# A change to a kernel

A Trainium2 kernel in Tile for eight cores. Each change is traced through the code before it is run; then its result is given, and at the end why.

## The inputs

From the reference program:

~~~python
kernel_name = 'mk_conv_preact_d2_conv_nhwc192_93ac73'
~~~

The reference program's inputs, by name, type and shape, before any split over the cores:

~~~text
x: bfloat16 [32, 56, 56, 192]
L0_conv_qkv_weight: bfloat16 [576, 192]
L0_conv_qkv_bias: bfloat16 [576]
L0_conv_proj_weight: bfloat16 [192, 192]
L0_conv_proj_bias: bfloat16 [192]
L0_conv_rel_bias_table: bfloat16 [169, 6]
L1_conv_Wv: bfloat16 [192, 192]
L1_conv_Wa: bfloat16 [192, 486]
L1_conv_ba: bfloat16 [486]
L1_conv_Wp: bfloat16 [192, 192]
L1_conv_bp: bfloat16 [192]
~~~

## The kernel

This version passes the check below. Parts that the changes do not touch are left out, as marked.

~~~python
from contextlib import nullcontext
import numpy as np
import ml_dtypes
import concourse.bass as bass
from concourse import mybir
from concourse.libnrt import PhysicalAddress
from concourse.replica_groups import get_dma_mask_from_physical
BF = mybir.dt.bfloat16
F32 = mybir.dt.float32
ALU = mybir.AluOpType
ACTF = mybir.ActivationFunctionType
AX = mybir.AxisListType
NIMG = 4
HW = 56
T = HW * HW
C = 192
SC = 32 ** -0.5
PIT = 60
PP = 58
def input_shard_spec():
    return {"x": (("core_a", "core_b", "hbm"), None, None, None)}
def _consts():
    bf = ml_dtypes.bfloat16
# ... lines 24 to 34 stand in the diff
    for p0 in (0, 64):
        pick[13 * (6 - r) + 6 - q, p0 + np.arange(49)] = 1
    c["pick"] = pick.astype(bf)
    rr = (r >= 4).astype(int)
    qq = (q >= 4).astype(int)
    def mask(row, col):
        reg = row * rr * 2 + col * qq
        return np.where(reg[:, None] != reg[None, :], -100.0, 0.0)
    def pair(a, b):
        out = np.zeros((128, 49), np.float32)
        out[0:49] = a
        out[64:113] = b
        return out
    mrow = np.stack([pair(mask(1, 0), mask(1, 0))] * 3 + [pair(mask(1, 0), mask(1, 1))], 1)
    mcol = pair(mask(0, 0), mask(0, 1))
    selm = np.zeros((128, 98), np.float32)
    selm[np.arange(49), np.arange(49)] = 1
    selm[64 + np.arange(49), 49 + np.arange(49)] = 1
    c["sel"] = selm.astype(bf)
    c["msk"] = np.concatenate([mrow.reshape(128, 196), mcol], 1).astype(bf)
    return c
def _ap(t, dims, off=0, p0=0):
    base = t.ap
    return bass.AP(t.tensor, t.offset + p0 * base[0][0] + off, dims)
def _compute(tc, ins, loc, nimg=NIMG, exchange=None):
    nc = tc.nc
    PE, DVE, ACT, POOL, SP = nc.tensor, nc.vector, nc.scalar, nc.gpsimd, nc.sync
    x = ins["x"].rearrange("b h w c -> b (h w) c")
    cs = {k: nc.inline_tensor(v, name="k_" + k) for k, v in _consts().items()}
    adram = nc.dram_tensor("adram", [nimg * 784, 1026], BF)
    with tc.sbuf_pool(name="res", bufs=1) as res, tc.sbuf_pool(name="w3", bufs=2) as w3:
        xT1 = res.tile([128, nimg, T], BF, name="xT1")
        xT2 = res.tile([128, nimg, T], BF, name="xT2")
        ident = res.tile([128, 128], BF, name="ident")
        gn = res.tile([128, 512], F32, name="gn")
        abd = [res.tile([128, 16, 756], BF, name=f"abd{i}") for i in range(2)]
        c0cm = tc.sbuf_pool(name="c0", bufs=1)
        c0 = c0cm.__enter__()
        wT1 = c0.tile([128, 576], BF, name="wT1")
        wT2 = c0.tile([128, 576], BF, name="wT2")
        pT1 = c0.tile([128, 192], BF, name="pT1")
        pT2 = c0.tile([128, 192], BF, name="pT2")
        pT1b = c0.tile([128, 128], BF, name="pT1b")
        pT2b = c0.tile([128, 128], BF, name="pT2b")
        sel = c0.tile([128, 98], BF, name="sel")
        msk = c0.tile([128, 245], BF, name="msk")
        pick = c0.tile([128, 128], BF, name="pick")
        tabs = c0.tile([128, 294], BF, name="tabs")
        bcol = c0.tile([128, 8], BF, name="bcol")
        wl = c0.tile([128, 486], BF, name="wl")
        wl2 = c0.tile([128, 486], BF, name="wl2")
        wa1 = res.tile([128, 486], BF, name="wa1")
        wa2 = res.tile([128, 486], BF, name="wa2")
        wv1 = res.tile([128, 192], BF, name="wv1")
        wv2 = res.tile([128, 192], BF, name="wv2")
        wp1 = res.tile([128, 192], BF, name="wp1")
        wp2 = res.tile([128, 192], BF, name="wp2")
        pbias = c0.tile([128, 2], F32, name="pbias")
        bias = res.tile([128, 6, 49], BF, name="bias")
        expB = res.tile([128, 6, 49], BF, name="expB")
        bqk = c0.tile([128, 4], F32, name="bqk")
        qb = ins["L0_conv_qkv_bias"]
        pb = ins["L0_conv_proj_bias"]
# ... lines 98 to 115 stand in the diff
            ACT.dma_start(out=tabs[0:85].rearrange("p (r e) -> p r e", r=7),
                          in_=bass.AP(tab.tensor, tab.offset, [[6, 85], [78, 7], [1, 42]]))
            ACT.dma_start(out=ident[:], in_=cs["ident"][:, :])
            ACT.dma_start(out=msk[:], in_=cs["msk"][:, :])
            ACT.dma_start(out=sel[:], in_=cs["sel"][:, :])
            def col(j, src, lo, n, p0=0):
                POOL.dma_start(out=bcol[p0:p0 + n, j:j + 1], in_=src[lo:lo + n].unsqueeze(1))
            for j in range(4):
                col(j, qb, 96 * j, 96)
            col(4, qb, 384, 128)
# ... lines 126 to 143 stand in the diff
            SP.dma_start(out=wp2[0:1], in_=ins["L1_conv_bp"][:].unsqueeze(0))
        def perms():
            def perm(dst, src, mul):
                DVE.tensor_scalar(out=dst.rearrange("p (q h) -> p q h", q=9),
                                  in0=src.rearrange("p (h q) -> p q h", q=9),
                                  scalar1=mul, scalar2=None, op0=ALU.mult)
            return [lambda: perm(wa1[:], wl[:], 0.25), lambda: perm(wa2[64:128], wl2[64:128], 0.25),
                    lambda: perm(wa2[0:1], wl2[0:1], 1.0)]
        mhalf = res.tile([128, 2, 1], F32, name="mhalf")
        pnames = {}
        def psp_name(psp):
            return pnames[id(psp)]
        def gn_pieces(stp, psp, src1, src2, res_, eps=1e-5, halves=True, inorder=False):
            st = stp.tile([128, 2, 7, 6], F32, name="bnst")
            ag = stp.tile([128, 2, 2], F32, name="bnag")
            out, hold = [], []
            def s1(k):
                DVE.bn_stats(out=st[:, 0, k, :], in_=src1[:, 448 * k:448 * k + 448])
            def s2(k):
                DVE.bn_stats(out=st[64:128, 1, k, :], in_=src2[64:128, 448 * k:448 * k + 448])
            def both(k):
                s1(k)
                s2(k)
# ... lines 167 to 180 left out
            def final1():
                ps = psp.tile([128, 512], F32, name=psp_name(psp))
                PE.matmul(ps[:, 0:2], gn[:, 0:128], ag[:, 0, :], start=True, stop=False)
                PE.matmul(ps[:, 0:2], gn[:, 128:256], ag[:, 1, :], start=False, stop=True)
                PE.matmul(ps[:, 2:4], gn[:, 256:384], ag[:, 0, :], start=True, stop=False)
                PE.matmul(ps[:, 2:4], gn[:, 384:512], ag[:, 1, :], start=False, stop=True)
                hold.append(ps)
            def final2():
                m2, ps = hold
                mv = stp.tile([128, 2, 2], F32, name="mv")
                DVE.tensor_copy(mv[:].rearrange("p a b -> p (a b)"), ps[:, 0:4])
# ... lines 192 to 194 left out
                POOL.tensor_tensor(out=m2[:], in0=mean, in1=mean, op=ALU.mult)
                POOL.tensor_tensor(out=vr[:], in0=mv[:, :, 1:2], in1=m2[:], op=ALU.subtract)
                POOL.tensor_scalar(out=vr[:], in0=vr[:], scalar1=0.0, scalar2=eps, op0=ALU.max, op1=ALU.add)
                POOL.tensor_tensor(out=y, in0=vr[:], in1=mhalf[:], op=ALU.pow)
                POOL.tensor_tensor(out=m2[:], in0=mean, in1=y, op=ALU.mult)
                POOL.tensor_scalar(out=sb[:, :, 1:2], in0=m2[:], scalar1=-1.0, scalar2=None, op0=ALU.mult)
# ... lines 201 to 212 left out
        def prep_stats(b, psp, halves=False):
            return gn_pieces(w3, psp, xT1[:, b, :], xT2[:, b, :], gn2[b], halves=halves)
        def prep_norm(b):
# ... lines 216 to 218 left out
            def norm(j, h):
                sb, xp, xt = r[0], (xp1, xp2)[j], (xT1, xT2)[j]
# ... lines 221 to 223 left out
            def pool(j, h, step):
                xp, pl, sl = ((xp1, pl1, slice(0, 128)), (xp2, pl2, slice(64, 128)))[j]
                t = ptmp[sl]
                if step == 0:
                    POOL.tensor_tensor(out=t, in0=xp[sl, 1 + 28 * h:29 + 28 * h:2, 2:58],
                                       in1=xp[sl, 2 + 28 * h:29 + 28 * h:2, 2:58], op=ALU.add)
                    return
                POOL.tensor_tensor(out=pl[sl, 392 * h:392 * h + 392].rearrange("p (i j) -> p i j", i=14),
# ... lines 232 to 236 left out
        def weights(b, g, psp):
            pl1, pl2 = pl1s[b % 2], pl2s[b % 2]
            hold = []
            def first():
# ... lines 241 to 243 left out
                PE.matmul(Lo, pl1[:, 112 * g:112 * g + 112], wa1[:], start=True, stop=False, skip_group_check=True)
                PE.matmul(Lo, pl2[:, 112 * g:112 * g + 112], wa2[:], start=False, stop=False, skip_group_check=True)
# ... lines 246 to 249 left out
            def second():
                L, nm = hold
                Lo = L[0:112, 0:486]
                PE.matmul(Lo, ident[0:112, 0:112], _ap(nm[:], [[54, 112], [0, 9], [1, 54]]), start=False, stop=True,
                          skip_group_check=True)
                e = w3.tile([128, 486], BF, name="e")
                ACT.activation(e[0:112], Lo, ACTF.Exp, scale=SC)
                hold.append(e)
                s4 = w3.tile([128, 216], F32, name="s4")
                POOL.tensor_tensor(out=s4[0:112], in0=e[0:112, 0:216], in1=e[0:112, 216:432], op=ALU.add)
                POOL.tensor_tensor(out=s4[0:112, 0:108], in0=s4[0:112, 0:108], in1=s4[0:112, 108:216], op=ALU.add)
                rs = w3.tile([128, 54], F32, name="rs")
                POOL.tensor_tensor(out=rs[0:112], in0=s4[0:112, 0:54], in1=s4[0:112, 54:108], op=ALU.add)
                POOL.tensor_tensor(out=rs[0:112], in0=rs[0:112], in1=e[0:112, 432:486], op=ALU.add)
                hold.append(rs)
            def third():
# ... lines 266 to 269 left out
                DVE.tensor_tensor(out=an[0:112].rearrange("p (q h) -> p q h", q=9),
                                   in0=e[0:112].rearrange("p (q h) -> p q h", q=9),
                                   in1=_ap(rb[:], [[54, 112], [0, 9], [1, 54]]), op=ALU.mult)
                r0 = b * 784 + 112 * g
                SP.dma_start(out=bass.AP(adram[:, :].tensor, r0 * 1026, [[1026, 112], [108, 9], [1, 54]]),
# ... lines 275 to 289 left out
        def abd_load(b, g0, g1):
            k = 2 if g0 == 4 else (b + (g0 == 2)) % 2
            A = abd[k]
            nt = 8 * (g1 - g0)
            for n in range(0, 14, 2):
                off = (b * 784 + 112 * g0 + n) * 1026
                src = bass.AP(adram[:, :].tensor, off, [[108, 18], [14 * 1026, nt], [1, 108]])
                SP.dma_start(out=A[9 * n:9 * n + 18, 0:nt, 54 * n:54 * n + 108], in_=src)
# ... lines 298 to 301 left out
        ENG = {mybir.EngineType.PE, mybir.EngineType.DVE, mybir.EngineType.Activation, mybir.EngineType.Pool}
        def layer0(safe):
            tag = "s" if safe else "f"
            with (
                tc.sbuf_pool(name="a1" + tag, bufs=1) as a1,
                tc.sbuf_pool(name="a2" + tag, bufs=2) as a2,
                tc.psum_pool(name="psA" + tag, bufs=1) as psA,
                tc.psum_pool(name="psO" + tag, bufs=2) as psO,
                tc.psum_pool(name="psM" + tag, bufs=3) as psM,
            ):
                NB = 2
                pnames[id(psO)] = "O"
                xns = [[a1.tile([128, T + 16], BF, name=f"xn{j}_{i}") for j in range(2)] for i in range(2)]
# ... lines 315 to 317 left out
                def gn_apply(b, inorder=False):
                    r = []
                    *stats, fin = gn_pieces(a2, psO, xT1[:, b, :], xT2[:, b, :], r, inorder=inorder)
                    xns_ = xns[b % 2]
                    ps_, is_ = T + 16, nimg * T
                    def norm(E, j, o, i):
                        sb = r[0]
                        if E is ACT:
                            ACT.activation(_ap(xns_[j][:], *o), _ap((xT1, xT2)[j][:, b, :], *i), ACTF.Identity,
                                           scale=sb[:, j, 0:1], bias=sb[:, j, 1:2])
                        else:
                            E.tensor_scalar(out=_ap(xns_[j][:], *o), in0=_ap((xT1, xT2)[j][:, b, :], *i),
# ... lines 330 to 347 left out
                    return stats, fin, wrap, [lambda Es=(ACT, POOL), wi=wi: row(wi, Es) for wi in range(8)]
                gn0 = gn_apply(0, True)
                for t in xns[0] + xns[1]:
                    DVE.memset(t[:, T:], 0.0)
                for t in qks:
                    DVE.memset(t[:, :, 392:408], 0.0)
                for t in vts:
                    DVE.memset(t[:, :, :, 32:33], 1.0)
                for t in Ps:
                    DVE.memset(t[:, 1176:1192], 1.0)
                if not safe:
                    load_first()
                    load_second()
                    bps = psM.tile([128, 512], F32, name="mm")
                    PE.matmul(bps[:, 0:294], pick[0:85], tabs[0:85], start=True, stop=True)
                    DVE.tensor_copy(bias[:].rearrange("p (j a) n -> p j a n", a=2),
                                    bps[:, 0:294].rearrange("p (n a j) -> p j a n", a=2, j=3))
                    ACT.activation(expB[:], bias[:], ACTF.Exp)
                    for f in gn0[0]:
                        f()
                    gn0[1][0]()
                    gn0[1][1]()
                    DVE.tensor_scalar(out=bqk[0:96, 0:2], in0=bcol[0:96, 0:2], scalar1=SC, scalar2=None, op0=ALU.mult)
                    DVE.tensor_copy(bqk[0:96, 2:4], bcol[0:96, 2:4])
                    gn0[1][2]()
# ... lines 373 to 381 stand in the diff
                        for t in range(28):
                            xr = a2.tile([128, 192], BF, name="xr")
# ... lines 384 to 390 stand in the diff
                    ps = psM.tile([128, 512], F32, name="mm")
                    for p0 in (0, 64):
                        for h in range(6):
                            PE.matmul(ps[p0:p0 + 49, 49 * h:49 * h + 49], bias[p0:p0 + 49, h, :],
                                      ident[p0:p0 + 49, p0:p0 + 49], start=True, stop=True)
                        DVE.tensor_copy(biasT[p0:p0 + 49], ps[p0:p0 + 49, 0:294].rearrange("p (h n) -> p h n", h=6))
                    for f in gn0[0] + list(gn0[1]):
                        f()
                def front_qk(ch, js):
                    b, wi = divmod(ch, 8)
                    xn1, xn2 = xns[b % 2]
# ... lines 402 to 411 stand in the diff
                    b, wi = divmod(ch, 8)
                    xn1, xn2 = xns[b % 2]
                    vt = vts[ch % 3]
                    ps = psM.tile([128, 512], F32, name="mm")
                    for k in range(2):
                        for par in range(2):
# ... lines 418 to 424 stand in the diff
                    wi = ch % 8
                    qk = qks[ch % NB]
                    first = True
                    for j in range(3):
                        st = True
                        if bia is not None:
                            PE.matmul(S[:, j, 0:392], ident[:], _ap(bia[:], [[294, 128], [49, 2], [0, 4], [1, 49]], 98 * j),
                                      start=True, stop=False, skip_group_check=True)
                            st = False
                        if wi == 7:
                            PE.matmul(S[:, j, 0:392], ident[:], _ap(msk[:], [[245, 128], [0, 2], [1, 196]]),
                                      start=st, stop=False, skip_group_check=True)
                        else:
                            o = S[:, j, 0:392].rearrange("p (a e) -> p a e", a=2)[:, :, 147:196]
                            PE.matmul(o, ident[:], _ap(msk[:], [[245, 128], [0, 2], [1, 49]], 196),
                                      start=st, stop=False, skip_group_check=True)
                    for pr in range(4):
                        for hh in range(2):
                            for r in range(3):
                                for par in range(2):
                                    c0 = 49 * (2 * pr + par)
                                    PE.matmul(S[64 * par:64 * par + 64, r, hh * 196 + pr * 49:hh * 196 + pr * 49 + 49],
                                              qk[32 * r:32 * r + 32, a + hh, c0:c0 + 64],
                                              qk[32 * r:32 * r + 32, c + hh, c0:c0 + 49],
                                              start=False, stop=True, skip_group_check=True)
                    if extra is not None:
                        for pr in range(4):
                            for hh in range(2):
                                for r in range(3):
                                    for par in range(2):
                                        sl = slice(64 * par, 64 * par + 49)
                                        i = (r * 2 + hh) * 4 + pr
                                        PE.matmul(S[64 * par:64 * par + 64, r, hh * 196 + pr * 49:hh * 196 + pr * 49 + 49],
                                                  _ap(extra[:], [[24, 49], [0, 64]], i, 64 * par), ident[sl, 64 * par:64 * par + 49],
                                                  start=False, stop=True, skip_group_check=True)
                def scores(ch):
# ... lines 461 to 471 left out
                    ACT.activation(P[:, 0:1176].rearrange("p (j e) -> p j e", j=3), S[:, :, 0:392], ACTF.Exp)
                    if not safe:
                        pv = P[:, 0:1176].rearrange("p (h k n) -> p h k n", h=6, k=4)
                        POOL.tensor_tensor(out=pv, in0=pv, in1=_ap(expB[:], [[294, 128], [49, 6], [0, 4], [1, 49]]), op=ALU.mult)
                ons, ots = {}, {}
                def av(ch):
                    P, vt = Ps[ch % NB], vts[ch % 3]
                    on = a2.tile([128, 4, 192], BF, name="on")
                    for hc in range(2):
                        O = psO.tile([128, 512], F32, name="O")
                        for k in range(2):
                            pr = 2 * hc + k
                            for h in range(6):
                                hh, r = divmod(h, 3)
                                for par in range(2):
                                    sl = slice(64 * par, 64 * par + 49)
                                    p0 = (r * 2 + hh) * 196 + pr * 49
                                    PE.matmul(O[64 * par:64 * par + 64, 198 * k + 33 * h:198 * k + 33 * h + 33],
                                              P[sl, p0:p0 + 64], vt[sl, pr, h, :], start=True, stop=True, skip_group_check=True)
                        Ov = O[:, 0:396].rearrange("p (e c) -> p e c", c=33)
                        z0 = 24 * ch + 12 * hc
                        DVE.reciprocal(out=zall[:, z0:z0 + 12], in_=Ov[:, :, 32])
                        DVE.tensor_tensor(out=on[:, 2 * hc:2 * hc + 2, :].rearrange("p k (h e) -> p (k h) e", h=6),
                                          in0=Ov[:, :, 0:32], in1=_ap(zall[:], [[NCH * 24, 128], [1, 12], [0, 32]], z0), op=ALU.mult)
                    ons[ch] = on
                def transp(ch):
                    on = ons.pop(ch)
                    ot = []
# ... lines 500 to 506 stand in the diff
                    ots[ch] = ot
                def proj(ch):
# ... lines 509 to 520 stand in the diff
                        for (ra, rb, u) in rows:
                            for (ca, cb, uc) in ((0, 53, 3), (53, 56, 0)):
                                d = img[:, u:u + rb - ra, uc:uc + cb - ca]
                                DVE.scalar_tensor_tensor(out=d, in0=pv[sl, ra:rb, ca:cb], scalar=pbias[sl, j:j + 1],
                                                         in1=d, op0=ALU.add, op1=ALU.add)
                plan = {}
                def put(ch, slot, f):
                    plan.setdefault((ch, slot), []).append(f)
                def work(ch, slot):
                    for f in plan.pop((ch, slot), []):
                        f()
                def put_stats(slots, stats, fin):
                    for (ch, slot), f in zip(slots, stats):
                        put(ch, slot, f)
                    ch = slots[-1][0] + (slots[-1][1] == "B")
                    put(ch, "A", fin[0])
                    put(ch + 1, "M", fin[1])
                    put(ch + 1, "A", fin[2])
                    put(ch + 2, "S", fin[3])
                AAB = lambda *chs: [(ch, k) for ch in chs for k in "AAB"]
                for wi in range(3, 8):
                    put(wi - 3, "B", gn0[3][wi])
                where = {1: [(-1, "B")] * 6 + AAB(0, 1) + [(2, "A")] * 2, 2: AAB(3, 4, 5, 6) + [(7, "A")] * 2,
                         3: AAB(8, 14) + [(15, "B"), (16, "B")] + AAB(17) + [(18, "A")] * 3}
                for b in range(1, nimg):
                    stats, fin, wrap, rows_ = gn_apply(b)
                    put_stats(where[b], stats, fin)
                    put(8 * b - 4, "B", rows_[0])
                    put(8 * b - 3, "B", lambda wrap=wrap: wrap((ACT, POOL)))
# ... lines 550 to 555 left out
                else:
                    for k, f in enumerate(clears()):
                        put((0, 0, 1, 1, 2, 2, 3, 3, 6, 6, 7, 7, 8, 8, 9, 9, 10)[k], "B", f)
                    for k, f in enumerate(perms()):
# ... lines 560 to 566 left out
                    for ch, (f, p0, p1) in zip((15, 15, 16, 16), prep_norm(0)):
                        put(ch, "A", f)
                        pools += [p0, p1]
                    for ch, f in zip((15, 16, 17, 18, 19, 20, 22, 23), pools):
                        put(ch, "B", f)
                    for ch, fs in zip((22, 23, 24, 25, 26, 27, 28), weights_all(0, psO)):
                        for c, k, f in zip((ch, ch, ch + 1), "MNA", fs):
# ... lines 574 to 576 left out
                def qkv(ch, js, hp):
                    if ch < NCH:
                        front_qk(ch, js)
# ... lines 580 to 613 left out
        def clears():
            def pads():
                for t in xp1s + xp2s:
                    POOL.memset(t[:, 0, :], 0.0)
                    POOL.memset(t[:, :, 0:2], 0.0)
            out = [pads]
            for t in pl2s:
                def f(t=t):
                    POOL.memset(t[0:64, :], 0.0)
                    POOL.memset(t[0:1, :], 1.0)
                out.append(f)
            az = [a[:].rearrange("p a b -> p (a b)").bitcast(F32) for a in abd[:2]]
            return out + [lambda a=a, k=k: POOL.memset(a[:, 864 * k:864 * k + 864], 0.0) for a in az for k in range(7)]
        def prefill():
            for b in range(nimg):
                for k in range(2):
                    SP.dma_start(out=adram[784 * b + 392 * k:784 * b + 392 * k + 392, :].flatten().rearrange("(p f) -> p f", p=112),
# ... lines 631 to 636 left out
        def ranges(k, hi, lo=[0]):
            z = zall[:, lo[0] if k else 0:hi]
            lo[0] = hi
            DVE.tensor_reduce(out=fr[:, 2 * k:2 * k + 1], in_=z, axis=AX.X, op=ALU.max)
            DVE.tensor_reduce(out=fr[:, 2 * k + 1:2 * k + 2], in_=z, axis=AX.X, op=ALU.min)
            if k == 0:
                DVE.memset(fone[:], 1.0)
                DVE.tensor_reduce(out=fr[:, 4:5], in_=bias[:], axis=AX.XY, op=ALU.max)
                DVE.tensor_reduce(out=fr[:, 5:6], in_=bias[:], axis=AX.XY, op=ALU.min)
        def flags(psp):
            for j, (lim, op) in enumerate(((1e30, ALU.is_le), (1e-30, ALU.is_ge)) * 2 + ((40.0, ALU.is_le), (-40.0, ALU.is_ge))):
                DVE.tensor_scalar(out=fk[:, j:j + 1], in0=fr[:, j:j + 1], scalar1=lim, scalar2=None, op0=op)
            DVE.tensor_reduce(out=fsum[:], in_=fk[:], axis=AX.X, op=ALU.add)
            fp = psp.tile([128, 512], F32, name="O")
            PE.matmul(fp[0:1, 0:1], fsum[:], fone[:], start=True, stop=True)
            DVE.tensor_scalar(out=flag[:], in0=fp[0:1, 0:1], scalar1=767.5, scalar2=None, op0=ALU.is_lt)
        with tc.manual_schedule(engines=ENG | {mybir.EngineType.SP}):
            layer0(False)
        _, (unsafe,) = nc.values_load_multi_w_load_instructions(flag[0:1, 0:1], min_val=0, max_val=1)
        with tc.If(unsafe > 0):
            with tc.manual_schedule(engines={mybir.EngineType.PE}):
                layer0(True)
        c0cm.__exit__(None, None, None)
        with (
            tc.sbuf_pool(name="b1", bufs=1) as b1,
            tc.sbuf_pool(name="b2", bufs=2) as b2,
            tc.sbuf_pool(name="b3", bufs=3) as b3,
            tc.sbuf_pool(name="b4", bufs=4) as b4,
            tc.psum_pool(name="psY", bufs=2) as psY,
            tc.psum_pool(name="psN", bufs=4) as psN,
        ):
            pnames[id(psN)] = "mm"
            abd.append(b1.tile([128, 8, 756], BF, name="abd2"))
            for k in range(4):
                POOL.memset(abd[2][:].rearrange("p a b -> p (a b)").bitcast(F32)[:, 756 * k:756 * k + 756], 0.0)
            ys2s = [b1.tile([128, 448], BF, name=f"ys2_{i}") for i in range(2)]
            for t in ys2s:
                POOL.memset(t[0:64, :], 0.0)
                POOL.memset(t[0:1, :], 1.0)
            Y, xcs, vss, yss = {}, {}, {}, {}
            land = [b1.tile([128, 7, 768], BF, name=f"land{i}") for i in range(3)]
            sends = []
            def deliver(b, g, ob):
                if exchange is None:
                    SP.dma_start(out=loc[b][448 * g:448 * g + 448, :].rearrange("(p a) c -> p (a c)", a=4), in_=ob)
                else:
# ... lines 683 to 703 stand in the diff
                vs = vss.pop((b, i))
                if ii == 0:
                    Y[(b, g)] = (psY.tile([128, 512], F32, name="Y0"), psY.tile([128, 512], F32, name="Y1"), set())
                for half in range(2):
                    t = tb + 2 * ii + half
                    j0 = 1 if half == 0 else 0
                    parts = [(g, 0, 2, 1)] + ([(g - 1, 7, 1, 0)] if g else []) if ii == 0 else [(g, 2 * ii - 1, 3, 0)]
                    for (gy, row, nrow, pi) in parts:
                        Y0, Y1, seen = Y[(b, gy)]
                        for pj0, npj in ((1, 2), (0, 1)):
                            js = j0 if pj0 == 0 else 0
                            nj = 14 - js
                            for h in range(6):
                                hh, r = divmod(h, 4)
                                po = 32 * r if hh == 0 else 64 + 32 * r
                                lhs = vs[0:126, half, 32 * h:32 * h + 32]
                                rhs = _ap(A[:], [[pitch, 126], [3, nrow], [54, nj], [1, npj]],
                                          t * 756 + h * 9 + pi * 3 + 54 * js + pj0)
                                Yb = (Y0, Y1)[hh]
                                c0 = row * 56 + 28 * half
                                if npj == 2:
                                    o = _ap(Yb[:], [[512, 32], [56, nrow], [1, 28]], c0, po)
                                else:
                                    o = _ap(Yb[:], [[512, 32], [56, nrow], [2, nj]], c0 + 2 * js - 1, po)
                                PE.matmul(o, lhs, rhs, start=h not in seen, stop=True, skip_group_check=True)
                                seen.add(h)
            def fold_out(b, g):
                Y0, Y1, _ = Y.pop((b, g))
                ys1 = b2.tile([128, 448], BF, name="ys1")
# ... lines 733 to 739 stand in the diff
                ps = psN.tile([128, 512], F32, name="mm")
                for u in range(2):
                    a = 2 * k + u
                    p0, p1 = 448 * g + a, 448 * g + 448
                    o = ps[0:112, 192 * u:192 * u + 192]
                    PE.matmul(ps[0:112, 192 * u:192 * u + 128], xT1[:, b, p0:p1:4], ident[:], start=u == 0,
                              stop=False, skip_group_check=True)
                    PE.matmul(ps[0:112, 192 * u + 128:192 * u + 192], xT2[:, b, p0:p1:4],
                              ident[:, 64:128], start=False, stop=False, skip_group_check=True)
                    PE.matmul(o, ys1[:, a::4], wp1[:], start=False, stop=False, skip_group_check=True)
                    PE.matmul(o, ys2[:, a::4], wp2[:], start=False, stop=True, skip_group_check=True)
                ACT.activation(ob[0:112, 2 * k:2 * k + 2].rearrange("p a c -> p (a c)"), ps[0:112, 0:384], ACTF.Copy)
                if k == 1:
                    yss.pop((b, g))
                    deliver(b, g, ob[0:112].rearrange("p a c -> p (a c)"))
            opened = []
            def open_exchange():
                if exchange is not None:
                    e = len(opened)
                    opened.append(exchange(e // 7, e % 7, land[e % 3][0:112]))
            def send_exchange():
                if sends and exchange is not None:
                    b, g, ob = sends.pop(0)
# ... lines 763 to 771 stand in the diff
                    if i == 0:
                        todo = {}
                        def at(row, f, *later):
                            todo.setdefault(row, []).append((f, later))
                        def at_stats(rows_, n):
                            *st, fin = prep_stats(n, psN)
                            for k, f in zip(rows_, st):
                                at(k, f)
                            at(rows_[-1] + 1, fin[0], *((1 + j, f) for j, f in enumerate(fin[1:])))
                        if b + 1 < nimg:
                            r0 = 0
                            for k, (f, p0, p1) in enumerate(prep_norm(b + 1)):
                                at(r0 + k, f, (2 + k, p0), (3 + k, p1))
                            r0 = 11
                            for k, (f, h, l) in enumerate(weights_all(b + 1, psN)):
                                at(r0 + 2 * k - k // 6, f, (1, h), (4, l))
                        if b + 2 < nimg:
                            at_stats((4, 5, 6, 7, 8, 9, 10), b + 2)
                    if i == 0 and b:
                        abd_load(b, 2, 4)
                    if i == 2:
                        abd_load(b, 4, 5)
                    if i == 9:
                        abd_load(b, 5, 7)
                    if i == 24 and b + 1 < nimg:
                        abd_load(b + 1, 0, 2)
                    if ii == 0:
# ... lines 799 to 808 stand in the diff
                        f()
                    for f, later in todo.get(i, []):
                        f()
                        for d, h in later:
                            late.setdefault(t + d, []).append(h)
                    aggregate(b, i)
                    if ii == 0 and t > 0:
                        bp, ip = rows[t - 1]
                        fold_out(bp, ip // 4)
                        tail = [lambda k=k, bp=bp, ip=ip: project(bp, ip // 4, k) for k in range(2)]
                for k in sorted(late):
                    for f in late[k]:
                        f()
                fold_out(nimg - 1, 6)
                project(nimg - 1, 6, 0)
                send_exchange()
                open_exchange()
                project(nimg - 1, 6, 1)
                send_exchange()
def kernel(tc, ins, outs):
    nc = tc.nc
    out = outs[0].rearrange("b h w c -> b (h w) c")
    def route(phys, node_id, logical):
# ... lines 832 to 839 left out
    def exchange(b, g, land):
        p0, n = 448 * g * C, 768
        block = tc.collective(replica_groups=[list(range(8))], shared_outs=[land], sems=1, alternate_barrier_sems=True)
        cc = block.__enter__()
        def send(ob):
            for arm in tc.SwitchCoreId([mybir.EngineType.Pool, mybir.EngineType.SP], n=128):
                r = arm.logical % 8
                if r == 0:
                    cc.wait_entry_barrier(synchronizes=[land])
                    cc.wait_inc(cc.sems[0], arrivals(arm), acquire=[land])
                    nc.sync.dma_start(out=bass.AP(out.tensor, b * T * C + p0, [[n, 112], [1, n]]), in_=ob)
                    dst = bass.AP(out.tensor, (NIMG + b) * T * C + p0, [[n, 112], [NIMG * T * C, 7], [1, n]])
                    nc.sync.dma_start(out=dst, in_=land)
                else:
                    cc.remote_dma(land[:, r - 1, :], ob, remote_sem=cc.sems[0],
# ... lines 855 to 857 left out
    _compute(tc, ins, None, NIMG, exchange)
~~~

## The check

Each version is built for the chip and then run in the instruction-level simulator with its race detector on. The run must end, and the outputs must be finite and agree with the reference within bounds. A version can fail by a data race, a semaphore race, a deadlock, NaN or inf, wrong values, a read of memory that it has not written, or a refusal by the build. The simulator fills memory that was never written with NaN and refuses most reads of bytes that still belong to an earlier tile. Tile gives a tile its slot at its first write; tiles of one tag take their slots in the order in which the code first writes them, while other ready work may be reordered; a deadlock over slots is found when the kernel is built.

## Change 1, to the kernel above

~~~diff
--- before.py
+++ after.py
@@ -24,11 +24,12 @@
     c = {}
     c["ident"] = np.eye(128, dtype=np.float32).astype(bf)
     ch1 = np.arange(128)
-    ch2 = np.where(np.arange(128) >= 64, np.arange(128) + 64, -1)
+    ch2 = 128 + np.arange(128) % 64
+    up2 = np.where(np.arange(128) >= 64, ch2, -1)
     def g(a, b):
         same = (a[:, None] // 6 == b[None, :] // 6) & (a[:, None] >= 0) & (b[None, :] >= 0)
         return same.astype(np.float32) / 6.0
-    c["gn"] = np.concatenate([g(ch1, ch1), g(ch2, ch1), g(ch1, ch2), g(ch2, ch2)], 1)
+    c["gn"] = np.concatenate([g(ch1, ch1), g(up2, ch1), g(ch1, ch2), g(up2, ch2)], 1)
     r = np.arange(49) // 7
     q = np.arange(49) % 7
     pick = np.zeros((85, 128), np.float32)
@@ -98,18 +99,20 @@
         Wa = ins["L1_conv_Wa"]
         def load_first():
             SP.dma_start_transpose(out=xT1[:, 0, :], in_=x[0, :, 0:128])
-            SP.dma_start_transpose(out=xT2[:, 0, :], in_=x[0, :, 64:192])
+            for p0 in (64, 0):
+                SP.dma_start_transpose(out=xT2[p0:p0 + 64, 0, :], in_=x[0, :, 128:192])
             SP.dma_start_transpose(out=wT1[:], in_=ins["L0_conv_qkv_weight"][:, 0:128])
-            SP.dma_start_transpose(out=wT2[:], in_=ins["L0_conv_qkv_weight"][:, 64:192])
+            for p0 in (0, 64):
+                SP.dma_start_transpose(out=wT2[p0:p0 + 64, :], in_=ins["L0_conv_qkv_weight"][:, 128:192])
             SP.dma_start_transpose(out=pT1[:], in_=ins["L0_conv_proj_weight"][:, 0:128])
-            SP.dma_start_transpose(out=pT2[:], in_=ins["L0_conv_proj_weight"][:, 64:192])
+            for p0 in (0, 64):
+                SP.dma_start_transpose(out=pT2[p0:p0 + 64, :], in_=ins["L0_conv_proj_weight"][:, 128:192])
             for b in range(1, nimg):
                 SP.dma_start_transpose(out=xT1[:, b, :], in_=x[b, :, 0:128])
-                SP.dma_start_transpose(out=xT2[:, b, :], in_=x[b, :, 64:192])
+                for p0 in (64, 0):
+                    SP.dma_start_transpose(out=xT2[p0:p0 + 64, b, :], in_=x[b, :, 128:192])
             POOL.memset(bcol[:], 0.0)
             POOL.memset(mhalf[:], -0.5)
-            POOL.memset(pT1b[:], 0.0)
-            POOL.memset(pT2b[:], 0.0)
             ACT.dma_start(out=gn[:], in_=cs["gn"][:, :])
             ACT.dma_start(out=pick[0:85], in_=cs["pick"][:, :])
             tab = ins["L0_conv_rel_bias_table"][:, :]
@@ -126,18 +129,17 @@
             col(5, qb, 512, 64, 64)
             col(6, pb, 0, 128)
             col(7, pb, 128, 64, 64)
-            POOL.memset(wT2[0:64, :], 0.0)
-            POOL.memset(pT2[0:64, :], 0.0)
+            col(7, pb, 128, 64)
         def load_second():
-            POOL.tensor_copy(pT1b[:, 64:128], pT1[:, 128:192])
-            POOL.tensor_copy(pT2b[64:128, 64:128], pT2[64:128, 128:192])
+            for dst, src in ((pT1b, pT1), (pT2b, pT2)):
+                POOL.tensor_copy(dst[:].rearrange("p (k c) -> p k c", k=2), _ap(src[:], [[192, 128], [0, 2], [1, 64]], 128))
             POOL.memset(wa2[:], 0.0)
-            POOL.memset(wv2[:], 0.0)
             POOL.memset(wp2[:], 0.0)
             SP.dma_start(out=wl[:], in_=Wa[0:128, :])
             SP.dma_start(out=wl2[64:128], in_=Wa[128:192, :])
             SP.dma_start(out=wl2[0:1], in_=ins["L1_conv_ba"][:].unsqueeze(0))
             SP.dma_start(out=wv1[:], in_=ins["L1_conv_Wv"][0:128, :])
+            SP.dma_start(out=wv2[0:64], in_=ins["L1_conv_Wv"][128:192, :])
             SP.dma_start(out=wv2[64:128], in_=ins["L1_conv_Wv"][128:192, :])
             SP.dma_start(out=wp1[:], in_=ins["L1_conv_Wp"][0:128, :])
             SP.dma_start(out=wp2[64:128], in_=ins["L1_conv_Wp"][128:192, :])
@@ -373,9 +375,9 @@
                     gn0[1][3]()
                     pps = psM.tile([128, 512], F32, name="mm")
                     PE.matmul(pps[:, 0:1], pT1[:, 0:128], bcol[:, 4:5], start=True, stop=False)
-                    PE.matmul(pps[:, 0:1], pT2[:, 0:128], bcol[:, 5:6], start=False, stop=True)
+                    PE.matmul(pps[:, 0:1], pT2[64:128, 0:128], bcol[64:128, 5:6], start=False, stop=True)
                     PE.matmul(pps[:, 1:2], pT1b[:], bcol[:, 4:5], start=True, stop=False)
-                    PE.matmul(pps[:, 1:2], pT2b[:], bcol[:, 5:6], start=False, stop=True)
+                    PE.matmul(pps[:, 1:2], pT2b[64:128], bcol[64:128, 5:6], start=False, stop=True)
                     DVE.tensor_tensor(out=pbias[:], in0=pps[:, 0:2], in1=bcol[:, 6:8], op=ALU.add)
                 else:
                     for b in range(nimg):
@@ -384,7 +386,9 @@
                             SP.dma_start(out=xr[0:112], in_=x[b, 112 * t:112 * t + 112, :])
                             for j, xt in enumerate((xT1, xT2)):
                                 ps = psM.tile([128, 512], F32, name="mm")
-                                PE.matmul(ps[:, 0:112], xr[0:112, 64 * j:64 * j + 128], ident[0:112, 0:112], start=True, stop=True)
+                                for p0, c0 in ((0, (0, 128)[j]), (64, (64, 128)[j])):
+                                    PE.matmul(ps[p0:p0 + 64, 0:112], xr[0:112, c0:c0 + 64], ident[0:112, 0:112],
+                                              start=True, stop=True, skip_group_check=True)
                                 DVE.tensor_copy(xt[:, b, 112 * t:112 * t + 112], ps[:, 0:112])
                     biasT = a1.tile([128, 6, 49], BF, name="biasT")
                     DVE.memset(biasT[:], 0.0)
@@ -402,10 +406,12 @@
                     r1 = xn1[:, 392 * wi:392 * wi + 392]
                     r2 = xn2[:, 392 * wi:392 * wi + 392]
                     qk = qks[ch % NB]
-                    for j in js:
-                        ps = psM.tile([128, 512], F32, name="mm")
-                        PE.matmul(ps[0:96, 0:392], wT1[:, 96 * j:96 * j + 96], r1, start=True, stop=False)
-                        PE.matmul(ps[0:96, 0:392], wT2[:, 96 * j:96 * j + 96], r2, start=False, stop=True)
+                    pss = [psM.tile([128, 512], F32, name="mm") for j in js]
+                    for j, ps in zip(js, pss):
+                        PE.matmul(ps[0:96, 0:392], wT1[:, 96 * j:96 * j + 96], r1, start=True, stop=False, skip_group_check=True)
+                    for j, ps, h in zip(js, pss, (slice(0, 64), slice(64, 128))):
+                        PE.matmul(ps[0:96, 0:392], wT2[h, 96 * j:96 * j + 96], r2[h], start=False, stop=True, skip_group_check=True)
+                    for j, ps in zip(js, pss):
                         ACT.activation(qk[:, j, 0:392], ps[0:96, 0:392], ACTF.Identity, bias=bqk[0:96, j:j + 1],
                                        scale=SC if j < 2 else 1.0)
                 def front_v(ch, hp):
@@ -418,7 +424,8 @@
                             o = ps[64 * par:64 * par + 64, 192 * k:192 * k + 192]
                             w0 = 392 * wi + 49 * (4 * hp + 2 * k + par)
                             PE.matmul(o, xn1[:, w0:w0 + 64], wT1[:, 384:576], start=True, stop=False, skip_group_check=True)
-                            PE.matmul(o, xn2[:, w0:w0 + 64], wT2[:, 384:576], start=False, stop=True, skip_group_check=True)
+                            PE.matmul(o, xn2[64 * par:64 * par + 64, w0:w0 + 64], wT2[64 * par:64 * par + 64, 384:576], start=False,
+                                      stop=True, skip_group_check=True)
                     DVE.tensor_copy(vt[:, 2 * hp:2 * hp + 2, :, 0:32],
                                     ps[:, 0:384].rearrange("p (k h e) -> p k h e", k=2, h=6))
                 def qk_mms(S, ch, a, c, bia, extra=None):
@@ -500,7 +507,12 @@
                     for j in range(2):
                         ps = psM.tile([128, 512], F32, name="mm")
                         for pr in range(4):
-                            PE.matmul(ps[:, 98 * pr:98 * pr + 98], on[:, pr, 64 * j:64 * j + 128], sel[:], start=True, stop=True)
+                            if j == 0:
+                                PE.matmul(ps[:, 98 * pr:98 * pr + 98], on[:, pr, 0:128], sel[:], start=True, stop=True)
+                            else:
+                                for p0 in (0, 64):
+                                    PE.matmul(ps[p0:p0 + 64, 98 * pr:98 * pr + 98], on[:, pr, 128:192], sel[:],
+                                              start=True, stop=True, skip_group_check=True)
                         o = a2.tile([128, 392], BF, name=f"o{j}")
                         ACT.activation(o[:], ps[:, 0:392], ACTF.Copy)
                         ot.append(o)
@@ -509,12 +521,14 @@
                     b, wi = divmod(ch, 8)
                     ot = ots.pop(ch)
                     v1, v2 = (o[:].rearrange("p (w r c) -> p r w c", w=8, r=7) for o in ot)
-                    for (l1, l2, dst, sl, j) in ((pT1[:, 0:128], pT2[:, 0:128], xT1, slice(0, 128), 0),
-                                                 (pT1b[:], pT2b[:], xT2, slice(64, 128), 1)):
-                        ps = psM.tile([128, 512], F32, name="mm")
-                        po = ps[:, 0:392]
-                        PE.matmul(po, l1, v1, start=True, stop=False)
-                        PE.matmul(po, l2, v2, start=False, stop=True)
+                    lo, hi = slice(0, 64), slice(64, 128)
+                    pss = [psM.tile([128, 512], F32, name="mm") for _ in range(2)]
+                    for ps, l1 in zip(pss, (pT1[:, 0:128], pT1b[:])):
+                        PE.matmul(ps[:, 0:392], l1, v1, start=True, stop=False, skip_group_check=True)
+                    for ps, l2, h in zip(pss, (pT2[:, 0:128], pT2b[:]), (lo, hi)):
+                        PE.matmul(ps[:, 0:392], l2[h], v2[h], start=False, stop=True, skip_group_check=True)
+                    for j, (ps, dst) in enumerate(zip(pss, (xT1, xT2))):
+                        po, sl = ps[:, 0:392], slice(0, 128)
                         pv = po.rearrange("p (r c) -> p r c", r=7)
                         img = dst[sl, b, :].rearrange("p (r c) -> p r c", r=56)
                         rows = [(0, 7, 7 * wi + 3)] if wi < 7 else [(0, 4, 52), (4, 7, 0)]
@@ -683,21 +697,26 @@
                     sends.append((b, g, ob))
             def im2col(b, i):
                 xp1, xp2 = xp1s[b % 2], xp2s[b % 2]
-                xc = b3.tile([128, 2, 252], BF, name="xc")
+                xc = b4.tile([128, 2, 252], BF, name="xc")
                 d = [[57 * PP, 128], [2, 28], [PP, 3], [1, 3]]
                 DVE.tensor_copy(_ap(xc[:], [[504, 128], [9, 28], [3, 3], [1, 3]]), _ap(xp1[:], d, 2 * i * PP + 1))
                 DVE.tensor_copy(_ap(xc[:], [[504, 128], [9, 28], [3, 3], [1, 3]], 252), _ap(xp2[:], d, 2 * i * PP + 1))
                 xcs[(b, i)] = xc
-            def values(b, i):
-                xc = xcs.pop((b, i))
-                vp = psN.tile([128, 512], F32, name="mm")
+            def values(pair):
+                vps = [psN.tile([128, 512], F32, name="mm") for _ in pair]
+                xs = [xcs.pop(r) for r in pair]
+                for vp, xc in zip(vps, xs):
+                    for half in range(2):
+                        PE.matmul(vp[0:126, 192 * half:192 * half + 192], xc[:, 0, 126 * half:126 * half + 126], wv1[:],
+                                  start=half == 0, stop=False, skip_group_check=True)
                 for half in range(2):
-                    o = vp[0:126, 192 * half:192 * half + 192]
-                    PE.matmul(o, xc[:, 0, 126 * half:126 * half + 126], wv1[:], start=True, stop=False)
-                    PE.matmul(o, xc[:, 1, 126 * half:126 * half + 126], wv2[:], start=False, stop=True)
-                vs = b3.tile([128, 2, 192], BF, name="vs")
-                ACT.activation(vs[0:126].rearrange("p a c -> p (a c)"), vp[0:126, 0:384], ACTF.Copy)
-                vss[(b, i)] = vs
+                    for vp, xc, h in zip(vps, xs, (slice(0, 64), slice(64, 128))):
+                        PE.matmul(vp[0:126, 192 * half:192 * half + 192], xc[h, 1, 126 * half:126 * half + 126], wv2[h],
+                                  start=False, stop=True, skip_group_check=True)
+                for r, vp in zip(pair, vps):
+                    vs = b4.tile([128, 2, 192], BF, name="vs")
+                    ACT.activation(vs[0:126].rearrange("p a c -> p (a c)"), vp[0:126, 0:384], ACTF.Copy)
+                    vss[r] = vs
             def aggregate(b, i):
                 g, ii = divmod(i, 4)
                 A, tb, pitch = As[(b, g)]
@@ -733,7 +752,7 @@
                 ys2 = ys2s[g % 2]
                 ACT.activation(ys1[:], Y0[:, 0:448], ACTF.Copy)
                 ACT.activation(ys2[64:128], Y1[64:128, 0:448], ACTF.Copy)
-                ob = b4.tile([128, 4, 192], BF, name="ob")
+                ob = b3.tile([128, 4, 192], BF, name="ob")
                 yss[(b, g)] = (ys1, ys2, ob)
             def project(b, g, k):
                 ys1, ys2, ob = yss[(b, g)]
@@ -763,9 +782,9 @@
                     opened[7 * b + g](ob)
             rows = [(b, i) for b in range(nimg) for i in range(28)]
             with tc.manual_schedule(engines=ENG | {mybir.EngineType.SP}):
-                im2col(*rows[0])
-                im2col(*rows[1])
-                values(*rows[0])
+                for t in range(4):
+                    im2col(*rows[t])
+                values(rows[0:2])
                 tail, late = [], {}
                 for t, (b, i) in enumerate(rows):
                     g, ii = divmod(i, 4)
@@ -799,10 +818,10 @@
                         send_exchange()
                     if t >= 6 and ii == 2:
                         open_exchange()
-                    if t + 2 < len(rows):
-                        im2col(*rows[t + 2])
-                    if t + 1 < len(rows):
-                        values(*rows[t + 1])
+                    if t + 4 < len(rows):
+                        im2col(*rows[t + 4])
+                    if t % 2 == 0 and t + 2 < len(rows):
+                        values(rows[t + 2:t + 4])
                     if tail and ii >= 2:
                         tail.pop(0)()
                     for f in late.pop(t, []):
~~~

### Trace

1. Hunks in order.
- `_consts`: `ch2` is 128..191 twice; `up2` keeps -1 below 64; the `gn` blocks change.
- `load_first`: xT2, wT2 and pT2 are loaded as two 64-partition transposes; memsets of pT1b, pT2b, wT2[0:64], pT2[0:64] go; bcol column 7 also gets partitions 0:64.
- `load_second`: pT1b/pT2b hold a doubled 64-column block; the wv2 memset goes, wv2[0:64] is loaded.
- pbias: K=64 second matmuls.
- Safe reload: four M=64 matmuls.
- `front_qk`, `front_v`, `proj`: K=64 halves, in `front_qk` and `proj` with paired psM "mm" tiles; `transp`: M=64 halves.
- Layer 1: xc and vs move to b4, `ob` to b3; `values` takes a pair; im2col runs four rows ahead.

2. Group norm. In `final1`, out[m] sums gn[k, m]·ag[k]. Columns 256:384 are g(ch1, ch2) and 384:512 are g(up2, ch2). Output partitions 0..63 and 64..127 now both get the mean for channels 128..191. Does the lower copy get counted twice? `up2` is -1 below 64, so rows 0..63 of ag[:, 1] have weight zero. The old `ch2` also gave those rows weight zero, so the finiteness needed of ag[0:64, 1] is unchanged; its initialisation is left out. g(up2, ch1) equals the old block. `final2` copies ps[:, 0:4] for all 128 partitions.

3. Loads. `xT2[p0:p0 + 64, b, :]` from [3136, 64] gives 64 partitions by 3136; wT2 and pT2 get 64×576 and 64×192. The Trainium skill asks for a 2-byte dtype, a partition count that is a multiple of 16, an SBUF destination and an HWDGE issuer: 64 fits, and the queue is SP. It warns that a free dim under 128 can fall back to a rearranged access pattern, slow but working. If each element became one descriptor, 64·3136 = 200,704 over 16 engines is 12,544 each, below 65,535. Every transpose issues from SP, so no second transposing stream arises. Both halves of each tensor are written before use. Whether the builder's call accepts 64 columns is not printed; some risk stays.

4. Who writes what the removed memsets used to? pT1b and pT2b: destination (p, 2, 64), source `[[192, 128], [0, 2], [1, 64]]` at 128, so all 128 columns on all partitions. wT2, pT2: both halves by DMA. wv2: 0:64 and 64:128 by DMA. bcol: zeroed, then column 7 filled in both halves and column 5 in 64:128. No byte is left bare.

5. pbias. `pT2[64:128, 0:128]` against `bcol[64:128, 5:6]` contracts channels 128..191. Column 1 uses pT1b and pT2b[64:128], both with doubled columns, so partitions 0..63 of pbias[:, 1] equal 64..127, and bcol column 7 is doubled too. The second start=True only clears bits, after column 0's group has closed. Correct.

6. Safe reload. j=0 gives c0 = 0, 64; j=1 gives 128, 128. Outputs are partitions 0:64 and 64:128, different quadrants, so each start touches only its own bits. The result is the layout of step 3.

7. `front_qk`. For a pair js, bank A takes full K then wT2[0:64]·r2[0:64]; bank B takes full K then the 64:128 half. The two row tiles write different banks, which keeps the rule the PSUM page quotes against different row tiles in one bank at the same time. A third j would be cut by the three-way zip and lose its second half; the callers of `qkv` are left out, while qk's j runs 0..3 and `hp` takes two values, which fits pairs. The lower half of xn2 must now hold true channels: the old r2 read all 128 partitions against zero weights, and the only printed memset of xns covers T: onwards, so the apply evidently writes every partition, now with the right scale from step 2. Its lines are left out.

8. `front_v`. par=0 uses rows 0:64 into partitions 0:64; par=1 uses rows 64:128 into 64:128, in one bank. Can the two row tiles collide? The hazard as measured is per bank × quadrant, and these occupy quadrants 0-1 and 2-3. Between them stands a full-K matmul that uses all rows. The half and its own preceding full matmul share rows, and matmuls complete in program order. Values: each half contracts all 64 channels once. No collision follows.

9. `transp`/`proj`. j=1 writes `on[:, pr, 128:192]` to both partition halves. `proj` takes pT2[0:64]·v2[0:64] into bank A, and pT2b[64:128]·v2[64:128] into bank B. pT1b's doubled columns make output rows 0..63 repeat 64..127, so xT2 gets the same residual in both halves with sl = 0:128. The copies stay equal for layer 1.

10. psM slots: bufs=3. `proj` and `front_qk` hold two each, and both are read out within the call; `front_v` and `transp` hold one at a time. Never more than two are live, so no slot cycle.

11. `values`. For bank vp0: half 0 start=True clears all four quadrants; half 1 start=False meets clear bits and overwrites columns 192..383. The K=64 matmuls then add: vp0 from rows 0:64, vp1 from 64:128, separate banks. wv2 matches in both halves. xc[0:64, 1] comes from the lower half of xp2, which im2col already read whole while the printed pads cover only borders; its norm write is left out, but with `sb` from step 2 it gives channels 128..191.

12. Row schedule. Before the loop: im2col 0..3, values 0,1. t=0: im2col 4 takes row 0's xc, already read; values 2,3. t=1: im2col 5. t=2: im2col 6 takes row 2's slot; values 4,5 take vs slots of rows 0 and 1, aggregated at t=0 and 1. Last: t=107 makes im2col 111, t=108 does values 110,111; t=110 skips. All 112 rows are covered. im2col of image b+1 starts at i=24; prep_norm's four pieces run at rows 0..3. In order.

13. psN slots: bufs=4. Row 11 leaves L of `first` open until row 12's late list. Row 12 is even, so `values` adds two: three. The earlier project tile is already evacuated by its own ACT copy. Later `first` rows 13, 15, 17, 19, 21, 22 hold one. It fits.

14. `ob` with 3. `fold_out` of g is at t=4g+4, and project k=1 at t=4g+7 appends it. The exact condition of `send_exchange` is left out, but it stands ahead of the next fold in the row, so one or two are live. Space: xc +1008, vs +768, ob −1536, that is +240 bytes; the total cannot be formed.

15. `project` of layer 1 reads xT2 whole against ident[:, 64:128], whose lower rows are zero; `weights` keeps pl2[0:64] and wa2[0:64] zero but for the bias row. Duplicated channels are not counted twice.

16. Weighing: no fault follows from the printed lines. The remaining doubts are the 64-column transpose, 240 bytes of SBUF, and unseen `qkv` callers. The riskiest new access is `xc[h, 1, ...]` with `wv2[h]` for the lower half, closed by `SP.dma_start(out=wv2[0:64], ...)` and the doubled `ch2`. The forecast is that the version passes.

Verdict before the run: it passes the check (chance of passing: 79 in 100).

### Result

The version passed the check.

## Why change 1 passed

A near version was refused by the build:

~~~text
ValueError: Not enough space for pool "b4" with 13 kb per partition, max_allocated=0 in MemoryType.SB. There was 11.90625 kb per partition left
Pool allocated at kernel.py:776
~~~

From that version to this one:

~~~diff
--- before.py
+++ after.py
@@ -675,4 +675,5 @@
             tc.sbuf_pool(name="b1", bufs=1) as b1,
             tc.sbuf_pool(name="b2", bufs=2) as b2,
+            tc.sbuf_pool(name="b3", bufs=3) as b3,
             tc.sbuf_pool(name="b4", bufs=4) as b4,
             tc.psum_pool(name="psY", bufs=2) as psY,
@@ -752,5 +753,5 @@
                 ACT.activation(ys1[:], Y0[:, 0:448], ACTF.Copy)
                 ACT.activation(ys2[64:128], Y1[64:128, 0:448], ACTF.Copy)
-                ob = b4.tile([128, 4, 192], BF, name="ob")
+                ob = b3.tile([128, 4, 192], BF, name="ob")
                 yss[(b, g)] = (ys1, ys2, ob)
             def project(b, g, k):
~~~

The place most easily broken is SBUF. Pairing the rows raises the buffers needed: four `im2col` calls precede the first `values`, and `values` at t=2 needs two `vs` tiles while rows 2 and 3 are still unread. So `xc` and `vs` take four slots each.

The line that pays for this is `ob = b3.tile([128, 4, 192], BF, name="ob")`. Padded to 32 bytes, `xc` is 1024 bytes, `vs` 768 and `ob` 1536. The near version keeps all three in `b4`: 4 × 3328 = 13312 bytes, the message's 13 kb, against 11.90625 kb = 12192 bytes. Here `b3` takes 3 × 1536 = 4608 and `b4` takes 4 × 1792 = 7168, together 11776 bytes, which fits by 416.

Three `ob` slots suffice: printed under `if ii == 0:`, `send_exchange()` comes before that row's `fold_out`. The capacity rule is the message's; the padding is Tile's.

The arithmetic also holds: the K=64 operands hold copies of channels 128..191, made by the doubled loads, the load into `wv2[0:64]`, the doubled `ch2`, the doubled columns of `pT1b` and `pT2b` with bcol column 7 filled in both halves and, for `proj`, the two M=64 matmuls of `transp`; some of the lines that write the normalised halves are left out, and only the pass speaks for them. Paired row tiles write separate banks. In `front_v` the two row tiles share a bank but write different quadrants, with a full-K matmul between them; the PSUM page quotes a rule against different row tiles in one bank at the same time, and the error it measured is per bank and quadrant.

On a chip. No chip run of this version is shown, and a pass in the simulator leaves that open.

The trace in hindsight. Steps 11 to 14 carry the pass, but step 14 left the deciding space sum open. Its "that is +240 bytes" is unpadded; with 1008 padded to 1024 the growth is 256, and step 16's "240 bytes" repeats it. Step 14 also says "The exact condition of `send_exchange` is left out": `if ii == 0:` stands printed directly before the hunk that opens with the call. Steps 2, 7 and 11 leaned on left-out lines for `ag`, the normalised lower halves and `xp2`. The pass settles, for the build and simulator, the 64-column transposes, the `qkv` pairs and the space.

To carry over. When a deeper row lead gives tiles more buffers, add every tag's padded bytes times its `bufs`, and check that any tag moved to fewer buffers still covers its live tiles.
